# A change to a kernel

A Trainium2 kernel in raw Bass. Each change is traced through the code before it is run; then its result is given, and at the end why.

## The inputs

From the reference program:

~~~python
kernel_name = 'mk_conv_seq_d4_conv_nhwc768_r2_ee526c'
~~~

The reference program's inputs, by name, type and shape:

~~~text
x: float32 [2, 64, 64, 384]
L0_conv_w1: float32 [2, 8, 48, 48]
L0_conv_b1: float32 [2, 8, 48]
L0_conv_w2: float32 [2, 8, 48, 48]
L0_conv_b2: float32 [2, 8, 48]
L1_conv_ln1_g: float32 [384]
L1_conv_ln1_b: float32 [384]
L1_conv_ln2_g: float32 [384]
L1_conv_ln2_b: float32 [384]
L1_conv_w1: float32 [2, 8, 48, 48]
L1_conv_b1: float32 [2, 8, 48]
L1_conv_w2: float32 [2, 8, 48, 48]
L1_conv_b2: float32 [2, 8, 48]
L1_conv_mlp_w1: float32 [384, 1536]
L1_conv_mlp_b1: float32 [1536]
L1_conv_mlp_w2: float32 [1536, 384]
L1_conv_mlp_b2: float32 [384]
L2_conv_w1r: float32 [48, 48]
L2_conv_w1i: float32 [48, 48]
L2_conv_b1: float32 [48, 2]
L2_conv_w2r: float32 [48, 48]
L2_conv_w2i: float32 [48, 48]
L2_conv_b2: float32 [48, 2]
L3_conv_w1: float32 [8, 48, 48, 2]
L3_conv_b1: float32 [8, 48, 2]
L3_conv_w2: float32 [8, 48, 48, 2]
L3_conv_b2: float32 [8, 48, 2]
~~~

## The kernel

This version passes the check below. Parts that the changes do not touch are left out, as marked.

~~~python
from contextlib import ExitStack
import concourse.bass as bass
from concourse import mybir
ALU = mybir.AluOpType
ACT = mybir.ActivationFunctionType
F32 = mybir.dt.float32
F32R = mybir.dt.float32r
P = 128
BATCH, SIDE, CHANNELS = 2, 64, 384
BLOCKS, BLOCK = 8, 48
PAIR = 2 * BLOCK
PAIRS = CHANNELS // PAIR
ROWPAIRS = SIDE * SIDE // P
CHUNK = 4
CHUNKS = ROWPAIRS // CHUNK
HALF = SIDE // 2
HIDDEN = 4 * CHANNELS
KC, HC = CHANNELS // P, HIDDEN // P
TOKENS = 4 * P
TILES = BATCH * SIDE * SIDE // TOKENS
LAG = 2
WPART = 2 * CHANNELS
WPARTS = KC * HIDDEN // WPART
LAMBDA = 0.01
ONE_ROW = PAIR
ONE_GELU = 8.0
LN_EPS = 1e-5
(C_D1, C_ID, C_D2, C_D2A, C_D2B, C_D5, C_D6) = [P * n for n in range(7)]
C_D5P, C_D5P0, C_SIGN = 7 * P, 9 * P, 11 * P
C_COLS = C_SIGN + 5
ROWS = PAIR + 1
SECOND, BIAS = ROWS, ROWS + PAIR
W_COLS = BIAS + 1
HALVES = 2
HALF_CHUNKS = CHUNKS // HALVES
W_STEPS = 8
STAGES = 6
POST_SKEW = 2
POST_STEPS = CHUNKS + POST_SKEW
POST_BESIDE = (((), (2,)), ((3,), (4, 5)), ((6,), (7,)), ((8, 9), ()))
F1_BESIDE = ((0,), (1,), (2, 3), (4, 5, 6), (7,))
class Layer:
    def __init__(self, index, kh, forward, inverse, act, shrink, norm, chain_base):
        self.index, self.kh = index, kh
        self.forward, self.inverse = forward, inverse
        self.act, self.shrink, self.norm = act, shrink, norm
# ... lines 47 to 59 left out
        self.units = index * 2 * PAIRS
# ... lines 61 to 64 left out
def iterate(engine, count, body):
    body(0, False)
    with engine.Fori(1, count - 1) as i:
        body(i, False)
    body(count - 1, True)
def first_of(i):
    return isinstance(i, int) and i == 0
def wait_past(engine, semaphore, value):
    if not isinstance(value, int) or value > 0:
        engine.wait_ge(semaphore, value)
def make_layers():
    layers, base = [], 0
    for index, (kh, fwd, inv, act, shrink, norm) in enumerate([
            (SIDE, 1.0, 1.0 / (SIDE * SIDE), ACT.Relu, True, False),
            (HALF, 1.0 / SIDE, 1.0 / SIDE, ACT.Gelu, False, True),
            (SIDE, 1.0 / SIDE, 1.0 / SIDE, ACT.Relu, True, False),
            (SIDE, 1.0 / SIDE, 1.0 / SIDE, ACT.Relu, True, False)]):
        layers.append(Layer(index, kh, fwd, inv, act, shrink, norm, base))
        base += 2 * PAIRS * layers[-1].n
        if index > 1:
            layers[-1].skip = 2 * PAIRS * layers[1].n
    return layers
def build(nc, x, consts, spectral, ln1, lncol_in, cols, w1, w2, b2, out):
    layers = make_layers()
    with ExitStack() as ctx:
        def sb(name, shape):
            return ctx.enter_context(nc.sbuf_tensor(name, shape, F32))
        def sbr(name, shape):
            return ctx.enter_context(nc.sbuf_tensor(name, shape, F32R))
        def sem(name):
            return ctx.enter_context(nc.semaphore(name))
        after = [nc.dram_tensor(f"after_{n}", (BATCH, SIDE * SIDE, CHANNELS), F32).ap() for n in range(4)]
        layer_in = [x, after[0], after[2], after[3]]
        layer_out = [after[0], after[1], after[3], out]
        UNIT = ROWPAIRS * PAIR
# ... lines 100 to 112 left out
        d6h, d6l = sbr("d6h", [P, P]), sbr("d6l", [P, P])
        w1h, w1l = sbr("w1h", [P, KC * HIDDEN]), sbr("w1l", [P, KC * HIDDEN])
        w2h, w2l = sbr("w2h", [P, KC * HIDDEN]), sbr("w2l", [P, KC * HIDDEN])
        with ExitStack() as scope:
            def sb(name, shape, dtype=F32):
                return scope.enter_context(nc.sbuf_tensor(name, shape, dtype))
            with nc.sbuf_tensor("wraw", [P, WPART], F32) as wraw, \
                    nc.sbuf_tensor("st", [P, BATCH * ROWPAIRS, PAIRS, 6], F32) as st:
# ... lines 121 to 127 left out
            with nc.sbuf_tensor("zf", [P, 2, 2, 2 * P], F32) as zf:
# ... lines 129 to 134 left out
            vth, vtl = sb("vth", [P, 2, CHUNK * PAIR], F32R), sb("vtl", [P, 2, CHUNK * PAIR], F32R)
# ... lines 136 to 139 left out
        with ExitStack() as scope:
            def sb(name, shape, dtype=F32):
                return scope.enter_context(nc.sbuf_tensor(name, shape, dtype))
# ... lines 143 to 151 left out
        ps = ctx.enter_context(nc.psum_tensor("ps", [P, 8, 512], F32))
        T_BANK, F2_BANK, T2_BANK, M1_BANK, M2_BANK, F5_BANK = range(6)
        F1_BANKS = (6, 7)
        TT_BANKS = (6, M1_BANK, 7, 6, M1_BANK, 7, 6, 7)
        F6_BANKS = (M2_BANK, F5_BANK)
# ... lines 157 to 162 left out
        f1_done, t_done, f2_done, m1_done = sem("f1_done"), sem("t_done"), sem("f2_done"), sem("m1_done")
        m2_done, f5_done, tt_done, f6_done = sem("m2_done"), sem("f5_done"), sem("tt_done"), sem("f6_done")
        y_ready, z_ready, zf_ready, h_ready = sem("y_ready"), sem("z_ready"), sem("zf_ready"), sem("h_ready")
        zf_low = sem("zf_low")
        clamped, u_ready, v_ready = sem("clamped"), sem("u_ready"), sem("v_ready")
        vt_high, vt_low, res_ready = sem("vt_high"), sem("vt_low"), sem("res_ready")
        t2_done, zs_ready = sem("t2_done"), sem("zs_ready")
        gcol_ready, shifted = sem("gcol_ready"), sem("shifted")
        centred, gained, ln_step, sum_ready = sem("centred"), sem("gained"), sem("ln_step"), sem("sum_ready")
        st_done, mv_ready, rs_step, rstd_ready = sem("st_done"), sem("mv_ready"), sem("rs_step"), sem("rstd_ready")
        wpart_loaded, wpart_high, wpart_low = sem("wpart_loaded"), sem("wpart_high"), sem("wpart_low")
        m_loaded = [sem("m_loaded0"), sem("m_loaded1")]
        m_stored = [sem("m_stored0"), sem("m_stored1")]
        st2_done, mv2_ready, rs2_step, rstd2_ready = sem("st2_done"), sem("mv2_ready"), sem("rs2_step"), sem("rstd2_ready")
        xh_ready, skip_ready = sem("xh_ready"), sem("skip_ready")
        turned, mt_ready, mt_high, mt_low = sem("turned"), sem("mt_ready"), sem("mt_high"), sem("mt_low")
        mm1_done, g_ready, g_high, g_low = sem("mm1_done"), sem("g_ready"), sem("g_high"), sem("g_low")
        mm2_done, om_ready = sem("mm2_done"), sem("om_ready")
        def basis(col, width=P):
            return const[:, col:col + width]
        def wpart(first, second, n):
            m = n % WPARTS
            return (first if n < WPARTS else second)[:, m * WPART:(m + 1) * WPART]
        ident = basis(C_ID)
        SPLIT_STEPS = {6 + n: n for n in range(WPARTS)}
        TURN_AT = 8
        def unit_view(a, b, i):
            return a[b].rearrange("(r p) c -> p r c", p=P)[:, :, bass.ds(i * PAIR, PAIR)]
        def half_view(a, b, i, part):
            n = ROWPAIRS // HALVES
            return unit_view(a, b, i)[:, part * n:(part + 1) * n]
        def half_buffer(t, part):
            n = UNIT // HALVES
            return t[:, part * n:(part + 1) * n].rearrange("p (r c) -> p r c", c=PAIR)
        def tile_view(a, n):
            return a.rearrange("b (n j p) c -> p (b n) j c", p=P, j=4)[:, bass.ds(n, 1)].rearrange("p o j c -> p (o j) c")
        block = ctx.enter_context(nc.Block())
        @block.sync
        def _(sp):
            sp.dma_start(const[:, 0:C_D2], consts[:, 0:C_D2]).then_inc(s_first, 16)
            def load_weights(L, i):
                sp.dma_start(wstage[0:ROWS, :, :],
                             spectral[L.index].rearrange("(g k) p n -> p g k n", k=2)[:, bass.ds(i, 1)]
                             .rearrange("p o k n -> p (o k) n")).then_inc(w_loaded, 16)
            def load_half(L, b, i, part):
                sp.dma_start(half_buffer(xs[b], part),
                             half_view(layer_in[L.index], b, i, part)).then_inc(x_loaded[b][part], 16)
            def spectral_layer(L, loaded, following):
                if not loaded:
                    for part in range(HALVES):
                        load_half(L, 0, 0, part)
                    sp.dma_start(const[:, C_D2:], consts[:, C_D2:]).then_inc(s_const, 16)
                    load_weights(L, 0)
                    for part in range(HALVES):
                        load_half(L, 1, 0, part)
                if L.index == 0:
                    split_loads(0)
                def body(i, last):
                    if not last or following:
                        sp.wait_ge(w_ready, W_STEPS * (PAIRS * L.index + 1) + i * W_STEPS)
                        load_weights(following if last else L, 0 if last else i + 1)
                    for b in range(BATCH):
                        if L.index == 1 and last and b == 1:
                            for part in range(HALVES):
                                sp.wait_ge(stored[0][part], 16 * PAIRS * (L.index + 1))
                            for r in range(2):
                                sp.dma_start(xm[:, r], tile_view(after[1], r)).then_inc(m_loaded[r], 16)
                        for part in range(HALVES):
                            sp.wait_ge(res_ready, CHUNKS * (L.units + b) + HALF_CHUNKS * (part + 1) + i * (2 * CHUNKS))
                            sp.dma_start(half_view(layer_out[L.index], b, i, part),
                                         half_buffer(res[:, b], part)).then_inc(stored[b][part], 16)
                            if not last:
                                load_half(L, b, i + 1, part)
                            elif following:
                                sp.wait_ge(stored[b][part], 16 * (PAIRS * L.index + 1))
                                load_half(following, b, 0, part)
                        if L.index == 0 and first_of(i) and b == 0:
                            split_loads(1)
                iterate(sp, PAIRS, body)
# ... lines 242 to 256 left out
            def token_mlp_moves():
# ... lines 258 to 260 left out
                def body(i, last):
                    for r in range(2):
                        if last and r == 1:
                            for n in range(2):
                                sp.wait_ge(m_stored[n], 16 * TILES // (2 * BATCH))
                            for part in range(HALVES):
                                load_half(layers[2], 0, 0, part)
                            load_weights(layers[2], 0)
                        sp.wait_ge(om_ready, 4 * (r + 1) + i * 8)
                        sp.dma_start(tile_view(after[2], 2 * i + r), om[:, r]).then_inc(m_stored[r], 16)
                        if not last:
                            sp.dma_start(xm[:, r], tile_view(after[1], 2 * i + (2 + r))).then_inc(m_loaded[r], 16)
                iterate(sp, TILES // 2, body)
                for r in range(2):
# ... lines 275 to 286 left out
        def _(pe):
            pe.wait_ge(s_first, 16)
            def f1(L, b, i, k):
                if L.norm:
                    pe.wait_ge(centred, CHUNKS * b + k + 1 + i * (2 * CHUNKS))
                    src = res[:, b]
                else:
                    if k % HALF_CHUNKS == 0:
                        pe.wait_ge(x_loaded[b][k // HALF_CHUNKS], 16 * (PAIRS * L.index + 1) + i * 16)
                    src = xs[b]
                if k >= 2:
                    pe.wait_ge(y_ready, CHUNKS * (L.units + b) + k - 1 + i * (2 * CHUNKS))
                for j in range(CHUNK):
                    r = CHUNK * k + j
                    mm = pe.matmul(ps[0:PAIR, F1_BANKS[k % 2], j * P:(j + 1) * P],
                                   src[:, r * PAIR:(r + 1) * PAIR], basis(C_D1), start=True, stop=True)
                mm.then_inc(f1_done, 1)
            def post(L, b, i, t, beside):
                base = CHUNKS * (L.units + b)
                if t == 0:
                    pe.wait_ge(v_ready, L.chain + (b + 1) * L.n + i * (2 * L.n))
                    if beside:
                        pe.wait_ge(y_ready, base + 2 * CHUNKS - 1 + i * (2 * CHUNKS))
                k = t - POST_SKEW
                if k >= 0:
                    pe.wait_ge(vt_low, base + k + 1 + i * (2 * CHUNKS))
                    if k >= 2:
                        pe.wait_ge(res_ready, base + k - 1 + i * (2 * CHUNKS))
                    for m, (d, data) in enumerate([(d6h, vth), (d6h, vtl), (d6l, vth)]):
                        mm = pe.matmul(ps[:, F6_BANKS[k % 2], 0:CHUNK * PAIR], d[:, :], data[:, k % 2, :],
                                       start=m == 0, stop=m == 2)
                    mm.then_inc(f6_done, 1)
                if t < CHUNKS:
                    for j in range(CHUNK):
                        r = 2 * (CHUNK * t + j)
                        mm = pe.transpose(ps[:, TT_BANKS[t], j * PAIR:(j + 1) * PAIR],
                                          v[0:PAIR, r:r + 2].rearrange("p a b c -> p (a b c)"),
                                          ident[0:PAIR, 0:PAIR])
                    mm.then_inc(tt_done, 1)
            def turn(r, i, k):
                if k == 0:
                    pe.wait_ge(xh_ready, 4 * (r + 1) + i * 8)
                if k >= 2:
                    pe.wait_ge(mt_ready, KC * r + k - 1 + i * (2 * KC))
                for j in range(4):
                    mm = pe.transpose(ps[:, TURN_BANKS[k % 2], j * P:(j + 1) * P],
                                      xh[:, r, j, k * P:(k + 1) * P], ident)
                mm.then_inc(turned, 1)
            def chain(L, b, i, before, after):
                done = L.chain + b * L.n
                step = 2 * L.n
                if before:
                    before_done = CHUNKS * (before[0].units + before[1] + 1)
                    for p in range(POST_SKEW):
                        post(*before, p, True)
                for t in range(L.n + STAGES - 1):
                    k = t - 5
                    if 0 <= k < L.n:
                        pe.wait_ge(u_ready, done + k + 1 + i * step)
                        if k == 0 and before:
                            pe.wait_ge(res_ready, before_done + before[2] * (2 * CHUNKS))
                        if k >= 1:
                            pe.wait_ge(v_ready, done + k + i * step)
                        for half, pos, col, width, to, first, final in L.groups[k][4]:
                            mm = pe.matmul(ps[0:PAIR, F5_BANK, to:to + width],
                                           u[:, k % 2, half, pos * PAIR:(pos + 1) * PAIR],
                                           basis(col, width), start=first, stop=final)
                        mm.then_inc(f5_done, 1)
                    k = t - 4
                    if 0 <= k < L.n:
                        pe.wait_ge(h_ready, 2 * (done + k + 1) + i * (2 * step))
                        if k == 0 and before:
                            pe.wait_ge(res_ready, before_done - 1 + before[2] * (2 * CHUNKS))
                        npos = L.groups[k][2]
                        to = ps[:, M2_BANK, 0:npos * 2 * PAIR].rearrange("p (a q n c) -> p a q n c", a=2, q=npos, n=2)
                        for pos in range(npos):
                            for n in range(2):
                                mm = pe.matmul(to[:, :, pos, n], h[0:ROWS, k % 2, n, pos * P:(pos + 1) * P],
                                               w[0:ROWS, n, SECOND:BIAS].rearrange("p (a c) -> p a c", a=2),
                                               start=True, stop=True)
                        mm.then_inc(m2_done, 1)
                    k = t - 3
                    if 0 <= k < L.n:
# ... lines 370 to 373 left out
                        if k == 0 and b == 0:
                            pe.wait_ge(w_ready, W_STEPS * (PAIRS * L.index + 1) + i * W_STEPS)
                        width = L.groups[k][2] * P
                        for n in range(2):
                            to = ps[0:ROWS, M1_BANK, n * 2 * P:n * 2 * P + width]
                            parts = [(wh, zfh), (wh, zfl), (wl, zfh)] if L.split else [(w, zf)]
                            for m, (weight, data) in enumerate(parts):
                                mm = pe.matmul(to, weight[0:PAIR, n, 0:ROWS], data[0:PAIR, k % 2, n, 0:width],
                                               start=m == 0, stop=m == len(parts) - 1)
                        mm.then_inc(m1_done, 1)
                    k = t - 2
                    if 0 <= k < L.n:
                        pe.wait_ge(zs_ready, done + k + 1 + i * step)
                        for pos in range(L.groups[k][2]):
                            for n in range(2):
                                at, to = (2 * pos + n) * PAIR, (2 * n + pos) * P
                                mm = pe.transpose(ps[0:PAIR, T2_BANK, to:to + P], zs[:, k % 2, at:at + PAIR], ident)
                        mm.then_inc(t2_done, 1)
                    k = t - 1
                    if 0 <= k < L.n:
# ... lines 394 to 397 left out
                        for ri in range(2):
                            for p0, rows, col, slots in L.groups[k][3]:
                                stop = slots[-1] + 1
                                by = slots[1] - slots[0] if len(slots) > 1 else 1
                                mm = pe.matmul(to[p0:p0 + rows, :, :, ri], basis(col + ri * SIDE, rows),
                                               src[:, slots[0]:stop:by], start=True, stop=True)
                        mm.then_inc(f2_done, 1)
                    if before and t < len(POST_BESIDE):
                        for p in POST_BESIDE[t][0]:
                            post(*before, p, True)
                    k = t
                    if k < L.n:
                        if k == 0:
                            if L.norm:
                                pe.wait_ge(shifted, b + 1 + i * 2)
                            else:
                                pe.wait_ge(y_ready, CHUNKS * (L.units + b + 1) + i * (2 * CHUNKS))
                        s0, slots = L.groups[k][0:2]
                        for j in range(slots):
                            mm = pe.transpose(ps[:, T_BANK, j * PAIR:(j + 1) * PAIR],
                                              y[0:PAIR, s0 + j].rearrange("p a b -> p (a b)"),
                                              ident[0:PAIR, 0:PAIR])
                        mm.then_inc(t_done, 1)
                    if before and t < len(POST_BESIDE):
                        for p in POST_BESIDE[t][1]:
                            post(*before, p, True)
                    if after and t >= L.n:
                        for p in F1_BESIDE[t - L.n]:
                            f1(*after, p)
                    if L.norm and not after and 0 <= t - L.n - 1 < KC:
                        turn(0, 0, t - L.n - 1)
            def spectral_layer(L, previous, following):
                if not previous:
                    for k in range(CHUNKS):
                        f1(L, 0, 0, k)
                    if L.index > 0:
                        pe.wait_ge(om_ready, 4 * TILES)
                    else:
                        pe.wait_ge(s_const, 16)
                        pe.wait_ge(basis_low, 1)
                def body(i, last):
                    before = (previous, 1, PAIRS - 1) if first_of(i) else (L, 1, i - 1)
                    after = (L, 0, i + 1) if not last else (following, 0, 0)
                    chain(L, 0, i, before if before[0] else None, (L, 1, i))
                    chain(L, 1, i, (L, 0, i), after if after[0] else None)
                iterate(pe, PAIRS, body)
                if not following:
                    for t in range(POST_STEPS):
                        post(L, 1, PAIRS - 1, t, False)
            def token_mlp():
                def first(r, i, n):
                    if n == 0:
                        pe.wait_ge(mt_low, KC * (r + 1) + i * (2 * KC))
                    if n >= 2:
                        pe.wait_ge(g_ready, HC * r + n - 1 + i * (2 * HC))
                    for k in range(KC):
                        at = slice(k * HIDDEN + n * P, k * HIDDEN + (n + 1) * P)
                        for m, (a, b) in enumerate([(w1h, mth), (w1h, mtl), (w1l, mth)]):
                            mm = pe.matmul(ps[:, MM1_BANKS[n % 2], :], a[:, at], b[:, r, k, :],
                                           start=k == 0 and m == 0, stop=k == KC - 1 and m == 2)
                    mm.then_inc(mm1_done, 1)
                def second(r, i, n):
                    pe.wait_ge(g_low, HC * r + n + 1 + i * (2 * HC))
                    if n == 0:
                        wait_past(pe, om_ready, 4 * r + i * 8)
                    at = slice(n * CHANNELS, (n + 1) * CHANNELS)
                    for j in range(4):
                        part = slice(j * P, (j + 1) * P)
                        for m, (a, b) in enumerate([(gh, w2h), (gh, w2l), (gl, w2h)]):
                            mm = pe.matmul(ps[:, MM2_BANKS[j], 0:CHANNELS], a[:, n % 4, part], b[:, at],
                                           start=n == 0 and m == 0, stop=n == HC - 1 and m == 2)
                        if n == HC - 1:
                            mm.then_inc(mm2_done, 1)
                def tile(r, i, following):
                    for t in range(HC + LAG):
                        if t < HC:
                            first(r, i, t)
                        if 0 <= t - TURN_AT < KC and following:
                            turn(*following, t - TURN_AT)
                        if t >= LAG:
                            second(r, i, t - LAG)
                def body(i, last):
                    tile(0, i, (1, i))
                    tile(1, i, None if last else (0, i + 1))
                pe.wait_ge(res_ready, CHUNKS * layers[2].units)
                iterate(pe, TILES // 2, body)
            spectral_layer(layers[0], None, layers[1])
# ... lines 485 to 489 left out
        def _(act):
            def f1(L, b, i, k):
                act.wait_ge(f1_done, CHUNKS * (L.units + b) + k + 1 + i * (2 * CHUNKS))
                r = 2 * CHUNK * k
                to = y[0:PAIR].rearrange("p k a r -> p r a k")[:, r:r + 2 * CHUNK]
                src = ps[0:PAIR, F1_BANKS[k % 2], :].rearrange("p (r a k) -> p r a k", a=2, k=HALF)
                if not L.norm:
                    act.activation(to, src, ACT.Copy).then_inc(y_ready, 1)
                    return
                if k == 0 and b == 0:
                    act.wait_ge(gcol_ready, 1 + i)
                act.activation(to, src, ACT.Identity, scale=gcol[0:PAIR, 0:1]).then_inc(y_ready, 1)
                if k == CHUNKS - 1:
                    act.wait_ge(y_ready, CHUNKS * (L.units + b + 1) + i * (2 * CHUNKS))
                    act.activation(y[0:PAIR, 0, 0, :], y[0:PAIR, 0, 0, :], ACT.Identity,
                                   bias=gcol[0:PAIR, 1:2]).then_inc(shifted, 1)
            def post(L, b, i, t):
                if t < CHUNKS:
                    act.wait_ge(tt_done, CHUNKS * (L.units + b) + t + 1 + i * (2 * CHUNKS))
                    act.activation(vth[:, t % 2, :], ps[:, TT_BANKS[t], 0:CHUNK * PAIR],
                                   ACT.Copy).then_inc(vt_high, 1)
            def turn(r, i, k):
                act.wait_ge(turned, KC * r + k + 1 + i * (2 * KC))
                act.activation(mt[:, k, :], ps[:, TURN_BANKS[k % 2], :], ACT.Identity,
                               scale=colp[:, HC + k:HC + k + 1],
                               bias=colp[:, HC + KC + k:HC + KC + k + 1]).then_inc(mt_ready, 1)
            def chain(L, b, i, before, after):
                done = L.chain + b * L.n
                step = 2 * L.n
                if before:
                    for p in range(POST_SKEW):
                        post(*before, p)
                for t in range(L.n + STAGES - 1):
                    k = t - 5
                    if 0 <= k < L.n:
                        act.wait_ge(f5_done, done + k + 1 + i * step)
                        s0, slots = L.groups[k][0:2]
                        act.activation(v[0:PAIR].rearrange("p r a k -> p k a r")[:, s0:s0 + slots],
                                       ps[0:PAIR, F5_BANK, 0:slots * P].rearrange("p (k a r) -> p k a r", a=2, r=SIDE),
                                       ACT.Copy, scale=L.inverse).then_inc(v_ready, 1)
                    k = t - 3
                    if 0 <= k < L.n:
                        act.wait_ge(m1_done, done + k + 1 + i * step)
                        width = L.groups[k][2] * P
                        for n in range(2):
                            act.activation(h[0:ROWS, k % 2, n, 0:width],
                                           ps[0:ROWS, M1_BANK, n * 2 * P:n * 2 * P + width],
                                           L.act, bias=w[0:ROWS, n, BIAS:W_COLS]).then_inc(h_ready, 1)
                    k = t - 2
                    if 0 <= k < L.n:
                        act.wait_ge(t2_done, done + k + 1 + i * step)
                        width = L.groups[k][2] * P
                        act.activation((zfh if L.split else zf)[0:PAIR, k % 2, :, 0:width],
                                       ps[0:PAIR, T2_BANK, :].rearrange("p (n m) -> p n m", n=2)[:, :, 0:width],
                                       ACT.Copy).then_inc(zf_ready, 1)
                    if before and t < len(POST_BESIDE):
                        for p in POST_BESIDE[t][0]:
                            post(*before, p)
                    k = t
                    if k < L.n:
                        act.wait_ge(t_done, done + k + 1 + i * step)
                        n = L.groups[k][1] * PAIR
                        act.activation(z[:, k % 2, 0:n], ps[:, T_BANK, 0:n], ACT.Copy).then_inc(z_ready, 1)
                    if before and t < len(POST_BESIDE):
                        for p in POST_BESIDE[t][1]:
                            post(*before, p)
                    if after and t >= L.n:
                        for p in F1_BESIDE[t - L.n]:
                            f1(*after, p)
                    if L.norm and not after and 0 <= t - L.n - 1 < KC:
                        if t == L.n + 1:
                            act.wait_ge(s_wts, 48)
                        turn(0, 0, t - L.n - 1)
                    if L.index == 0 and first_of(i) and t in SPLIT_STEPS:
                        n = b * WPARTS + SPLIT_STEPS[t]
                        act.wait_ge(wpart_loaded, 16 * (n + 1))
                        act.activation(wpart(w1h, w2h, n), wraw[:, :], ACT.Copy).then_inc(wpart_high, 1)
            def spectral_layer(L, previous, following):
                if not previous:
                    for k in range(CHUNKS):
                        f1(L, 0, 0, k)
                def body(i, last):
                    before = (previous, 1, PAIRS - 1) if first_of(i) else (L, 1, i - 1)
                    after = (L, 0, i + 1) if not last else (following, 0, 0)
                    chain(L, 0, i, before if before[0] else None, (L, 1, i))
                    chain(L, 1, i, (L, 0, i), after if after[0] else None)
                iterate(act, PAIRS, body)
                if not following:
                    for t in range(POST_STEPS):
                        post(L, 1, PAIRS - 1, t)
            def token_mlp():
                def first(r, i, n):
                    act.wait_ge(mm1_done, HC * r + n + 1 + i * (2 * HC))
                    wait_past(act, g_low, HC * r + n - 1 + i * (2 * HC))
                    act.activation(g[:, n % 2, :], ps[:, MM1_BANKS[n % 2], :], ACT.Gelu,
                                   bias=colp[:, n:n + 1]).then_inc(g_ready, 1)
                    act.wait_ge(g_ready, HC * r + n + 1 + i * (2 * HC))
                    act.activation(gh[:, n % 4, :], g[:, n % 2, :], ACT.Copy).then_inc(g_high, 1)
                def tile(r, i, following):
                    for t in range(HC):
                        first(r, i, t)
                        if 0 <= t - TURN_AT < KC and following:
                            turn(*following, t - TURN_AT)
                def body(i, last):
                    tile(0, i, (1, i))
                    tile(1, i, None if last else (0, i + 1))
                act.wait_ge(res_ready, CHUNKS * layers[2].units)
                iterate(act, TILES // 2, body)
            spectral_layer(layers[0], None, layers[1])
# ... lines 599 to 603 left out
        def _(dve):
            dve.wait_ge(s_const, 16)
            dve.tensor_copy(d6h[:, :], basis(C_D6)).then_inc(basis_high, 1)
            dve.wait_ge(basis_high, 1)
            dve.tensor_tensor(d6l[:, :], basis(C_D6), d6h[:, :], ALU.subtract).then_inc(basis_low, 1)
            def chain(L, b, i, before, extra):
                done = L.chain + b * L.n
                step = 2 * L.n
                urgent = L.norm or isinstance(i, int) and i == PAIRS - 1
                shrunk = done - L.skip
                if before:
                    for p in range(POST_SKEW):
                        post(*before, p)
                for t in range(L.n + STAGES - 1):
                    k = t - 4
                    if 0 <= k < L.n:
                        dve.wait_ge(m2_done, done + k + 1 + i * step)
                        n = L.groups[k][2] * PAIR
                        if L.shrink:
                            dve.tensor_scalar(clamp[:, 0:2 * n], ps[:, M2_BANK, 0:2 * n], LAMBDA, -LAMBDA,
                                              ALU.min, ALU.max).then_inc(clamped, 1)
                            dve.wait_ge(clamped, shrunk + k + 1 + i * step)
                        for half in range(2):
                            rows = slice(half * SIDE, (half + 1) * SIDE)
                            for ri in range(2):
                                at = slice(ri * n, (ri + 1) * n)
                                to = u[ri * SIDE:(ri + 1) * SIDE, k % 2, half, 0:n]
                                if L.shrink:
                                    ins = dve.tensor_tensor(to, ps[rows, M2_BANK, at], clamp[rows, at], ALU.subtract)
                                else:
                                    ins = dve.tensor_copy(to, ps[rows, M2_BANK, at])
                        ins.then_inc(u_ready, 1)
                    k = t - 2
                    if 0 <= k < L.n and L.split:
                        dve.wait_ge(zf_ready, done + k + 1 + i * step)
                        width = L.groups[k][2] * P
                        dve.tensor_tensor(zfl[0:PAIR, k % 2, :, 0:width],
                                          ps[0:PAIR, T2_BANK, :].rearrange("p (n m) -> p n m", n=2)[:, :, 0:width],
                                          zfh[0:PAIR, k % 2, :, 0:width], ALU.subtract).then_inc(zf_low, 1)
                    k = t - 1
                    if 0 <= k < L.n:
                        dve.wait_ge(f2_done, done + k + 1 + i * step)
                        n = L.groups[k][2] * 2 * PAIR
                        dve.tensor_scalar(zs[:, k % 2, 0:n], ps[:, F2_BANK, 0:n],
                                          L.forward, None, ALU.mult).then_inc(zs_ready, 1)
                    if before and t < len(POST_BESIDE):
                        for p in POST_BESIDE[t][0] + POST_BESIDE[t][1]:
                            post(*before, p)
                    if before and before[0].index == 0:
                        now = {1: (0, 1), 2: (2, 3), 3: (4, 5), 4: (6, 7)} if urgent else {3 + k: (k,) for k in range(CHUNKS)}
                        for k in now.get(t, ()):
                            unit_statistics(*before[1:], k)
                    for work in extra.get(t, ()):
                        work()
            def split(n):
                dve.wait_ge(wpart_high, n + 1)
                dve.tensor_tensor(wpart(w1l, w2l, n), wraw[:, :], wpart(w1h, w2h, n),
                                  ALU.subtract).then_inc(wpart_low, 1)
            def aggregate(b, part):
                n = ROWPAIRS // HALVES
                dve.wait_ge(st_done, (2 * PAIRS - 1 + b) * ROWPAIRS)
                for r in range(b * ROWPAIRS + part * n, b * ROWPAIRS + (part + 1) * n):
                    dve.bn_aggr(mv[:, r, :], st[:, r].rearrange("p a b -> p (a b)")).then_inc(mv_ready, 1)
            def centre(b, i, k):
                if k % HALF_CHUNKS == 0:
                    part = k // HALF_CHUNKS
                    dve.wait_ge(x_loaded[b][part], 16 * (PAIRS + 1) + i * 16)
                    dve.wait_ge(stored[b][part], 16 * PAIRS + i * 16)
                if k == 0:
                    if first_of(i):
                        dve.wait_ge(mv_ready, (b + 1) * ROWPAIRS)
                        dve.wait_ge(rstd_ready, b + 1)
                for r in range(k * CHUNK, (k + 1) * CHUNK):
                    at, row = slice(r * PAIR, (r + 1) * PAIR), b * ROWPAIRS + r
                    ins = dve.tensor_scalar(res[:, b, at], xs[b][:, at], mv[:, row, 0:1], rstd[:, row:row + 1],
                                            ALU.subtract, ALU.mult)
                ins.then_inc(centred, 1)
            def post(L, b, i, t):
                base = CHUNKS * (L.units + b)
                k = t - POST_SKEW
                if k == 0:
                    if L.norm:
                        dve.wait_ge(sum_ready, b + 1 + i * 2)
                    else:
                        for part in range(HALVES):
                            dve.wait_ge(x_loaded[b][part], 16 * (PAIRS * L.index + 1) + i * 16)
                    if not L.norm and not (L.index == 0 and first_of(i)):
                        for part in range(HALVES):
                            dve.wait_ge(stored[b][part], 16 * PAIRS * L.index + i * 16)
                if k >= 0:
                    dve.wait_ge(f6_done, base + k + 1 + i * (2 * CHUNKS))
                    at = slice(k * CHUNK * PAIR, (k + 1) * CHUNK * PAIR)
                    dve.tensor_tensor(res[:, b, at], ps[:, F6_BANKS[k % 2], 0:CHUNK * PAIR], xs[b][:, at],
                                      ALU.add).then_inc(res_ready, 1)
                if t < CHUNKS:
                    dve.wait_ge(vt_high, base + t + 1 + i * (2 * CHUNKS))
                    dve.tensor_tensor(vtl[:, t % 2, :], ps[:, TT_BANKS[t], 0:CHUNK * PAIR], vth[:, t % 2, :],
                                      ALU.subtract).then_inc(vt_low, 1)
            def unit_statistics(b, i, k):
                dve.wait_ge(res_ready, CHUNKS * b + k + 1 + i * (2 * CHUNKS))
                for r in range(k * CHUNK, (k + 1) * CHUNK):
                    dve.bn_stats(st[:, b * ROWPAIRS + r, i if isinstance(i, int) else bass.ds(i, 1), :],
                                 res[:, b, r * PAIR:(r + 1) * PAIR]).then_inc(st_done, 1)
            def statistics(r, i):
                dve.wait_ge(m_loaded[r], 16 + i * 16)
                for j in range(4):
                    dve.bn_stats(stat[:, j, :], xm[:, r, j, :]).then_inc(st2_done, 1)
                dve.wait_ge(st2_done, 4 * (r + 1) + i * 8)
                dve.tensor_copy(counts[:, :], stat[:, :, 0])
                for j in range(4):
                    dve.bn_aggr(mv2[:, r, j, :], stat[:, j, :]).then_inc(mv2_ready, 1)
            def normalise(r, i):
                dve.wait_ge(mv2_ready, 4 * (r + 1) + i * 8)
                dve.wait_ge(rstd2_ready, r + 1 + i * 2)
                for j in range(4):
                    dve.tensor_scalar(xh[:, r, j, :], xm[:, r, j, :], mv2[:, r, j, 0:1], rstd2[:, r, j:j + 1],
                                      ALU.subtract, ALU.mult).then_inc(xh_ready, 1)
            def split_input(r, i, k):
                dve.wait_ge(mt_ready, KC * r + k + 1 + i * (2 * KC))
                dve.tensor_copy(mth[:, r, k, :], mt[:, k, :]).then_inc(mt_high, 1)
                dve.wait_ge(mt_high, KC * r + k + 1 + i * (2 * KC))
                dve.tensor_tensor(mtl[:, r, k, :], mt[:, k, :], mth[:, r, k, :],
                                  ALU.subtract).then_inc(mt_low, 1)
            def spectral_layer(L, previous, following):
                def centre_steps(b, i):
                    return {L.n - 1 + n: [lambda n=n: (centre(b, i, 2 * n), centre(b, i, 2 * n + 1))]
                            for n in range(CHUNKS // 2)}
                def body(i, last):
                    first, second = {}, {}
                    if L.index == 0 and first_of(i):
                        first = {t: [lambda n=n: split(n)] for t, n in SPLIT_STEPS.items()}
                        second = {t: [lambda n=n: split(WPARTS + n)] for t, n in SPLIT_STEPS.items()}
                    if L.norm:
                        first = centre_steps(1, i)
                        if first_of(i):
                            first.update({4 + part: [lambda part=part: aggregate(1, part)] for part in range(HALVES)})
                        if not last:
                            second = centre_steps(0, i + 1)
                        else:
                            second = {L.n - 2: [lambda: statistics(0, 0)], L.n: [lambda: normalise(0, 0)]}
                    if L.index == 0 and last:
                        second = centre_steps(0, 0)
                        second.update({4 + part: [lambda part=part: aggregate(0, part)] for part in range(HALVES)})
                    before = (previous, 1, PAIRS - 1) if first_of(i) else (L, 1, i - 1)
                    chain(L, 0, i, before if before[0] else None, first)
                    chain(L, 1, i, (L, 0, i), second)
                iterate(dve, PAIRS, body)
                if not following:
                    for t in range(POST_STEPS):
                        post(L, 1, PAIRS - 1, t)
                        if L.norm and t < KC:
                            split_input(0, 0, t)
            def token_mlp():
                def split_hidden(r, i, n):
                    dve.wait_ge(g_high, HC * r + n + 1 + i * (2 * HC))
                    dve.tensor_tensor(gl[:, n % 4, :], g[:, n % 2, :], gh[:, n % 4, :],
                                      ALU.subtract).then_inc(g_low, 1)
                def results(r, i):
                    if r == 0 and first_of(i):
                        for part in range(HALVES):
                            dve.wait_ge(stored[1][part], 16 * PAIRS * 2)
                    dve.wait_ge(skip_ready, r + 1 + i * 2)
                    wait_past(dve, m_stored[r], i * 16)
                    for j in range(4):
                        dve.wait_ge(mm2_done, 4 * r + j + 1 + i * 8)
                        dve.tensor_tensor(om[:, r, j, :], ps[:, MM2_BANKS[j], 0:CHANNELS], xm[:, r, j, :],
                                          ALU.add).then_inc(om_ready, 1)
                def tile(r, i, following):
                    for t in range(HC):
                        split_hidden(r, i, t)
                        if following:
                            if t == TURN_AT - 5:
                                statistics(*following)
                            if t == TURN_AT - 3:
                                normalise(*following)
                            if 0 <= t - TURN_AT < KC:
                                split_input(*following, t - TURN_AT)
                    results(r, i)
                def body(i, last):
                    tile(0, i, (1, i))
                    tile(1, i, None if last else (0, i + 1))
# ... lines 785 to 791 left out
        def _(pool):
# ... lines 793 to 795 left out
            def weights(L, i):
                pool.wait_ge(w_loaded, 16 * (PAIRS * L.index + 1) + i * 16)
                wait_past(pool, m2_done, L.chain + i * (2 * L.n))
                real = C_SIGN + (1 if L.act == ACT.Gelu else 0)
# ... lines 800 to 817 left out
                pool.tensor_copy(high[:, :, BLOCK:ROWS], src[0:PAIR, :, BLOCK:ROWS]).then_inc(w_ready, 1)
                pool.wait_ge(w_ready, W_STEPS * (PAIRS * L.index + 1) - 1 + i * W_STEPS)
                pool.tensor_tensor(wl[0:PAIR], to[0:PAIR, :, 0:ROWS], high, ALU.subtract).then_inc(w_ready, 1)
            def norm_columns(i):
                if not first_of(i):
                    pool.wait_ge(shifted, i * 2)
                pool.tensor_tensor(gcol[0:PAIR, :], lncol[0:PAIR, bass.ds(i, 1), :].rearrange("p o a -> p (o a)"),
                                   const[0:PAIR, C_SIGN + 3:C_SIGN + 5], ALU.mult).then_inc(gcol_ready, 1)
            def gain(b, i):
                rv = res[:, b, :].rearrange("p (r c) -> p r c", c=PAIR)
                gain = lnrow[:, 0:1, bass.ds(i * PAIR, PAIR)].to_broadcast([P, ROWPAIRS, PAIR])
                pool.wait_ge(f1_done, CHUNKS * (layers[1].units + b + 1) + i * (2 * CHUNKS))
                pool.tensor_tensor(rv, rv, gain, ALU.mult).then_inc(gained, 1)
            def residual(b, i):
                xv = xs[b][:, :].rearrange("p (r c) -> p r c", c=PAIR)
                rv = res[:, b, :].rearrange("p (r c) -> p r c", c=PAIR)
                shift = lnrow[:, 1:2, bass.ds(i * PAIR, PAIR)].to_broadcast([P, ROWPAIRS, PAIR])
                pool.wait_ge(gained, b + 1 + i * 2)
                pool.tensor_tensor(xv, xv, rv, ALU.add).then_inc(ln_step, 1)
                pool.wait_ge(ln_step, b + 1 + i * 2)
                pool.tensor_tensor(xv, xv, shift, ALU.add).then_inc(sum_ready, 1)
            def spectral_layer(L, previous, following):
                def body(i, last):
                    if L.norm:
                        gain(1, i)
                        residual(1, i)
                    if not last:
                        if L.norm:
                            norm_columns(i + 1)
                        weights(L, i + 1)
                        if L.norm:
                            gain(0, i + 1)
                            residual(0, i + 1)
                    elif following:
                        if following.norm:
                            pool.wait_ge(s_wts, 48)
                            norm_columns(0)
                            root(0)
                        weights(following, 0)
                        if following.norm:
                            gain(0, 0)
                            root(1)
                            residual(0, 0)
                if not previous:
                    weights(L, 0)
                iterate(pool, PAIRS, body)
            def root(b):
                at = slice(b * ROWPAIRS, (b + 1) * ROWPAIRS)
                pool.wait_ge(mv_ready, (b + 1) * ROWPAIRS)
                pool.tensor_tensor(rstd[:, at], mv[:, at, 1], eps[:, :].to_broadcast([P, ROWPAIRS]), ALU.add).then_inc(rs_step, 1)
                pool.wait_ge(rs_step, 3 + b)
                pool.tensor_tensor(rstd[:, at], rstd[:, at], power[:, :].to_broadcast([P, ROWPAIRS]), ALU.pow).then_inc(rstd_ready, 1)
            def token_mlp():
                def root2(r, i):
                    pool.wait_ge(mv2_ready, 4 * (r + 1) + i * 8)
                    pool.tensor_tensor(rstd2[:, r, :], mv2[:, r, :, 1], eps[:, :].to_broadcast([P, 4]), ALU.add).then_inc(rs2_step, 1)
                    pool.wait_ge(rs2_step, r + 1 + i * 2)
                    pool.tensor_tensor(rstd2[:, r, :], rstd2[:, r, :], power[:, :].to_broadcast([P, 4]), ALU.pow).then_inc(rstd2_ready, 1)
                    pool.wait_ge(s_wts, 64)
                    pool.wait_ge(xh_ready, 4 * (r + 1) + i * 8)
                    pool.tensor_tensor(xm[:, r], xm[:, r], b2row[:, :].unsqueeze(1).to_broadcast([P, 4, CHANNELS]),
                                       ALU.add).then_inc(skip_ready, 1)
# ... lines 880 to 887 left out
def host_constants():
# ... lines 889 to 902 left out
    d5a = np.block([[c, o], [-s, o]])
    def pair(first):
        m = np.zeros((2, 2, HALF, 2, 2 * SIDE))
        for slot, d in enumerate((first, d5)):
            m[:, slot, :, slot, :] = d.reshape(2, SIDE, 2 * SIDE)[:, :HALF]
        return m.reshape(P, 4 * SIDE)
# ... lines 909 to 914 left out
def pack_spectral(w1, b1, w2, b2, one):
    import numpy as np
    t = np.zeros((BLOCKS, ROWS, W_COLS), np.float32)
    for row in range(2):
        rows = slice(row * BLOCK, (row + 1) * BLOCK)
        for to in range(2):
            t[:, rows, to * BLOCK:(to + 1) * BLOCK] = w1[row ^ to]
            t[:, rows, SECOND + to * BLOCK:SECOND + (to + 1) * BLOCK] = w2[row ^ to]
        t[:, ONE_ROW, SECOND + row * BLOCK:SECOND + (row + 1) * BLOCK] = b2[row]
        t[:, rows, BIAS] = b1[row]
    t[:, ONE_ROW, BIAS] = one
    return t
def kernel(**inputs):
# ... lines 928 to 931 left out
    def all_blocks(t):
        return np.broadcast_to(t, (BLOCKS,) + t.shape)
# ... lines 934 to 956 left out
    args = [nc.dram_tensor(k, t.shape, mybir.dt.from_np(t.dtype), kind="ExternalInput").ap() for k, t in arrays.items()]
    out = nc.dram_tensor("out", (BATCH, SIDE * SIDE, CHANNELS), F32, kind="ExternalOutput").ap()
# ... lines 959 to 962 left out
~~~

## The check

Each version is built for the chip and then run in the instruction-level simulator with its race detector on. The run must end, and the outputs must be finite and agree with the reference within bounds. A version can fail by a data race, a semaphore race, a deadlock, NaN or inf, wrong values, a read of memory that it has not written, or a refusal by the build. The simulator fills memory that was never written with NaN and refuses most reads of bytes that still belong to an earlier tile. The race detector takes semaphore waits and drains, with what follows from them, as order. Queue order serves between TensorE's matmuls and transposes, except in the row-tile case below; on another engine it does not order a compute instruction's write after an earlier compute instruction's read, whatever the distance. It also counts as data races, when nothing orders them, two engines on one PSUM bank and 32-partition quadrant, reads included; two matmuls from different row tiles of one tiling mode into one bank and quadrant; and two Pool instructions in which different Q7 cores both read or both write the same 16 partitions, the cores being counted from each operand's start partition. A wait on an engine's compute instruction covers its earlier compute instructions. Most reads of SBUF or PSUM bytes last written under another tensor's name are refused, padding included.

## Change 1, to the kernel above

~~~diff
--- before.py
+++ after.py
@@ -185,6 +185,7 @@
             return (first if n < WPARTS else second)[:, m * WPART:(m + 1) * WPART]
         ident = basis(C_ID)
         SPLIT_STEPS = {6 + n: n for n in range(WPARTS)}
+        AGGREGATE_AT = (6, 4)
         TURN_AT = 8
         def unit_view(a, b, i):
             return a[b].rearrange("(r p) c -> p r c", p=P)[:, :, bass.ds(i * PAIR, PAIR)]
@@ -307,22 +308,28 @@
                     pe.wait_ge(v_ready, L.chain + (b + 1) * L.n + i * (2 * L.n))
                     if beside:
                         pe.wait_ge(y_ready, base + 2 * CHUNKS - 1 + i * (2 * CHUNKS))
-                k = t - POST_SKEW
-                if k >= 0:
-                    pe.wait_ge(vt_low, base + k + 1 + i * (2 * CHUNKS))
-                    if k >= 2:
-                        pe.wait_ge(res_ready, base + k - 1 + i * (2 * CHUNKS))
-                    for m, (d, data) in enumerate([(d6h, vth), (d6h, vtl), (d6l, vth)]):
-                        mm = pe.matmul(ps[:, F6_BANKS[k % 2], 0:CHUNK * PAIR], d[:, :], data[:, k % 2, :],
-                                       start=m == 0, stop=m == 2)
-                    mm.then_inc(f6_done, 1)
-                if t < CHUNKS:
-                    for j in range(CHUNK):
-                        r = 2 * (CHUNK * t + j)
-                        mm = pe.transpose(ps[:, TT_BANKS[t], j * PAIR:(j + 1) * PAIR],
-                                          v[0:PAIR, r:r + 2].rearrange("p a b c -> p (a b c)"),
-                                          ident[0:PAIR, 0:PAIR])
-                    mm.then_inc(tt_done, 1)
+                    elif L.norm:
+                        pe.wait_ge(mt_ready, KC)
+                def to_frequencies():
+                    if t < CHUNKS:
+                        for j in range(CHUNK):
+                            r = 2 * (CHUNK * t + j)
+                            mm = pe.transpose(ps[:, TT_BANKS[t], j * PAIR:(j + 1) * PAIR],
+                                              v[0:PAIR, r:r + 2].rearrange("p a b c -> p (a b c)"),
+                                              ident[0:PAIR, 0:PAIR])
+                        mm.then_inc(tt_done, 1)
+                def to_columns():
+                    k = t - POST_SKEW
+                    if k >= 0:
+                        pe.wait_ge(vt_low, base + k + 1 + i * (2 * CHUNKS))
+                        if k >= 2:
+                            pe.wait_ge(res_ready, base + k - 1 + i * (2 * CHUNKS))
+                        for m, (d, data) in enumerate([(d6h, vth), (d6h, vtl), (d6l, vth)]):
+                            mm = pe.matmul(ps[:, F6_BANKS[k % 2], 0:CHUNK * PAIR], d[:, :], data[:, k % 2, :],
+                                           start=m == 0, stop=m == 2)
+                        mm.then_inc(f6_done, 1)
+                for part in (to_frequencies, to_columns) if t == POST_SKEW else (to_columns, to_frequencies):
+                    part()
             def turn(r, i, k):
                 if k == 0:
                     pe.wait_ge(xh_ready, 4 * (r + 1) + i * 8)
@@ -424,8 +431,8 @@
                     if after and t >= L.n:
                         for p in F1_BESIDE[t - L.n]:
                             f1(*after, p)
-                    if L.norm and not after and 0 <= t - L.n - 1 < KC:
-                        turn(0, 0, t - L.n - 1)
+                    if L.norm and not after and 0 <= t - L.n - 2 < KC:
+                        turn(0, 0, t - L.n - 2)
             def spectral_layer(L, previous, following):
                 if not previous:
                     for k in range(CHUNKS):
@@ -506,6 +513,8 @@
             def post(L, b, i, t):
                 if t < CHUNKS:
                     act.wait_ge(tt_done, CHUNKS * (L.units + b) + t + 1 + i * (2 * CHUNKS))
+                    if t >= 2:
+                        act.wait_ge(f6_done, CHUNKS * (L.units + b) + t - 1 + i * (2 * CHUNKS))
                     act.activation(vth[:, t % 2, :], ps[:, TT_BANKS[t], 0:CHUNK * PAIR],
                                    ACT.Copy).then_inc(vt_high, 1)
             def turn(r, i, k):
@@ -556,10 +565,10 @@
                     if after and t >= L.n:
                         for p in F1_BESIDE[t - L.n]:
                             f1(*after, p)
-                    if L.norm and not after and 0 <= t - L.n - 1 < KC:
-                        if t == L.n + 1:
+                    if L.norm and not after and 0 <= t - L.n - 2 < KC:
+                        if t == L.n + 2:
                             act.wait_ge(s_wts, 48)
-                        turn(0, 0, t - L.n - 1)
+                        turn(0, 0, t - L.n - 2)
                     if L.index == 0 and first_of(i) and t in SPLIT_STEPS:
                         n = b * WPARTS + SPLIT_STEPS[t]
                         act.wait_ge(wpart_loaded, 16 * (n + 1))
@@ -650,7 +659,7 @@
                         for p in POST_BESIDE[t][0] + POST_BESIDE[t][1]:
                             post(*before, p)
                     if before and before[0].index == 0:
-                        now = {1: (0, 1), 2: (2, 3), 3: (4, 5), 4: (6, 7)} if urgent else {3 + k: (k,) for k in range(CHUNKS)}
+                        now = {AGGREGATE_AT[L.index] - 3 + n: (2 * n, 2 * n + 1) for n in range(4)} if urgent else {3 + k: (k,) for k in range(CHUNKS)}
                         for k in now.get(t, ()):
                             unit_statistics(*before[1:], k)
                     for work in extra.get(t, ()):
@@ -736,14 +745,14 @@
                     if L.norm:
                         first = centre_steps(1, i)
                         if first_of(i):
-                            first.update({4 + part: [lambda part=part: aggregate(1, part)] for part in range(HALVES)})
+                            first[AGGREGATE_AT[1]] = [lambda part=part: aggregate(1, part) for part in range(HALVES)]
                         if not last:
                             second = centre_steps(0, i + 1)
                         else:
-                            second = {L.n - 2: [lambda: statistics(0, 0)], L.n: [lambda: normalise(0, 0)]}
+                            second = {L.n - 1: [lambda: statistics(0, 0)], L.n + 1: [lambda: normalise(0, 0)]}
                     if L.index == 0 and last:
                         second = centre_steps(0, 0)
-                        second.update({4 + part: [lambda part=part: aggregate(0, part)] for part in range(HALVES)})
+                        second[AGGREGATE_AT[0]] = [lambda part=part: aggregate(0, part) for part in range(HALVES)]
                     before = (previous, 1, PAIRS - 1) if first_of(i) else (L, 1, i - 1)
                     chain(L, 0, i, before if before[0] else None, first)
                     chain(L, 1, i, (L, 0, i), second)
~~~

### Trace

1. The hunks in order:
 - New `AGGREGATE_AT = (6, 4)`.
 - PE `post`: split into `to_frequencies` (TT banks, `tt_done`) and `to_columns` (F6 banks, `f6_done`). Their order flips at t == 2. A wait `mt_ready >= KC` is added when not beside and `L.norm`.
 - PE and ACT `turn`: one step later (offset 2), with the `s_wts` wait moved alongside.
 - ACT `post`: new `f6_done` wait from t = 2, guarding `vth`.
 - DVE `unit_statistics`: urgent steps come from `AGGREGATE_AT` (`st`, `st_done`).
 - DVE dictionaries: `aggregate` sits in one entry; `statistics` and `normalise` move one step later (`stat`, `mv2`, `xh`).

2. PE `post` control flow. The `elif L.norm` pairs with `if beside:` inside `if t == 0`. The two closures run at once in the `for part in` loop, so t and base are the current ones. t = 0 and 1 run only transposes; t = 2 runs transposes, then k = 0; t = 3 runs k = 1, then transposes; t = 9 runs only k = 7. Counts per post remain 8 for `tt_done` and 8 for `f6_done`.

3. Does the flip remove an order that `vth` relied on? Before, tt_done for t followed the matmul k = t-2 on PE, and the Trainium skill states that MATMULs complete in program order. At t = 2 that no longer holds. ACT writes `vth[:, 0, :]` at t = 2, and matmul k = 0 reads it. The added wait is `f6_done >= base + 1`, exactly k = 0. At t = 3 it is base + 2, k = 1; at t = 7 it is base + 6, k = 5. Each is the last reader of slot t % 2. DVE's read of the same slot is covered because k = 0 waits `vt_low >= base + 1`. At t = 0 and 1 there is no new wait, but tt_done still follows the earlier post's k = 6 and 7. The `vth` slots stay ordered.

4. `vtl` slot 0 at t = 2: DVE waits `f6_done` for k = 0 in the same call, ahead of the subtract. The flip does not touch that.

5. Can the new ACT wait close a cycle? ACT at t = 2 needs f6 k = 0. PE issues it right after the t = 2 transposes, needing `vt_low` base + 1, which DVE gives in post t = 0 from `vt_high` t = 0, already issued by ACT. ACT at t = 3 needs k = 1, issued before PE's t = 3 transposes, needing vt_low base + 2 from DVE's t = 1. For t = 4, k = 2 needs vt_low base + 3 and `res_ready` base + 1; DVE gives both at t = 2, after ACT's t = 2. Each need points to an earlier step. In chain step 0, PE issues the T-bank transposes before post 2, and ACT takes t_done before post 2, so the lists agree too.

6. Transposes t = 2 write bank 7 and no longer follow the `vt_low` wait. Who read bank 7 last? Beside another chain it is f1 k = 7 of that chain. The t = 0 wait, `y_ready` base + 15, reaches only k = 6. But post 2 lies in `POST_BESIDE[0][1]`, after the chain's own k = 0 wait: `y_ready >= CHUNKS * (L.units + b + 1)`, all eight chunks, or `shifted`, which ACT raises after the same count. Bank 7 is free by then, including across a layer change, since the units continue.

7. Bank 7 when not beside. In layer 3 the last f1 was consumed before the chain, and the previous TT t = 7 was covered by k = 7's `vt_low` wait. In layer 1 the `turn` transposes come between; TURN_BANKS is in left-out lines. The new wait `mt_ready >= 3` at t = 0 means ACT has evacuated all three turn banks, whichever they are. ACT issues its turns inside the chain, before its posts, so this wait is reachable.

8. The other TT banks: t = 3 reuses bank 6 of t = 0, after k = 1 waits base + 2; t = 4 reuses M1 after base + 3; t = 5 reuses 7 after base + 4; t = 7 reuses 7 of t = 5 after base + 6. These orders are unaltered.

9. `turn` at steps L.n + 2 to L.n + 4; the loop ends at L.n + 4, so all three run. ACT's test `t == L.n + 2` meets its first turn. DVE does `normalise` at L.n + 1, after work needing only m2_done that PE issues at L.n + 1. PE's turn at L.n + 2 then finds xh_ready = 4. `rstd2_ready` comes from Pool's `root2`, after `residual(1, last)`, whose f1_done was reached before this chain. `statistics` at L.n - 1 waits m_loaded[0], whose store came from posts finished by step 3. No cycle shows.

10. Do the dictionary keys collide? `second[6]` would replace a centre step if L.n - 1 were 6 in layer 0. `__init__` is partly left out, but F5 places slots * 128 fp32 columns in one bank, so a group has at most 4 slots. Layer 0 has the full kh = 64 and `v` has 32 slots, giving L.n >= 8. Centre steps start at 7 or later, so key 6 is free. `first[4]` uses a key that the passing version also used, now without key 5. The lambdas bind `part` by default argument, so both halves run.

11. Statistics steps. In layer 0 on the last unit they run at 3, 4, 5, 6 with chunk pairs (0,1) to (6,7). Posts have finished k = 7 at step 3. `now` runs before `extra`, so at step 6 all 7 * 32 = 224 `st_done` are issued before `aggregate(0)` waits for 224. Layer 1 uses 1 to 4; posts give k = 0 at step 0, 3 at step 1, 5 at step 2, 7 at step 3, enough for pairs at each step. `aggregate(1)` waits 256 at step 4. `centre` overwrites `res` only from L.n - 1, and the DVE wait on st_done lies in between.

12. Pool: `root(0)` needs mv_ready 32 from step 6, and `centre(0,0)` at step 7 or later needs rstd_ready 1; `weights(following, 0)` comes after. `root(1)` needs 64 from layer 1 step 4. Both precede their users. Does `zf` share bytes with `st`? If it does, ACT's first `zf` write follows f1_done, centred and mv_ready, thus after aggregate(0). `aggregate(1)` did not move later, and its 4096-byte extent could reach only early b = 0 rows beyond `wraw`.

13. Weighing: no fault was followed to the end. The riskiest access is the t = 2 `vth` write after the flip, closed by `act.wait_ge(f6_done, CHUNKS * (L.units + b) + t - 1 + i * (2 * CHUNKS))`; next is bank 7, closed by the chain's `y_ready` wait and by `mt_ready >= KC`. The residual doubt is the left-out allocations. The forecast is a pass.

Verdict before the run: it passes the check (chance of passing: 90 in 100).

### Result

The version passed the check.

## Why change 1 passed

A near version failed with a data race:

~~~text
PsumBankConflict: PSUM bank conflict (core 0): PE WRITE(ps) and the earlier Activation READ(ps) both use PSUM bank 6, partitions 0-31, and nothing orders them: the earlier instruction is Activation instruction #951 and engine PE is only synchronized with Activation instructions through #950.
Prior Instruction I-13760 : ACT Activation wait:S[turned]>=3 out=[dt.float32@mt_set+1024:[[1536, 128], [1, 512]]] in=[dt.float32@ps_set+3072:[[4096, 128], [1, 512]], dt.float32@colp_set+17:[[18, 128], [1, 1]], dt.float32@colp_set+14:[[18, 128], [1, 1]], 0] func=ActivationFunctionType.Identity  update:S[mt_ready]++1
[cut]
~~~

From that version to this one:

~~~diff
--- before.py
+++ after.py
@@ -309,4 +309,6 @@
                     if beside:
                         pe.wait_ge(y_ready, base + 2 * CHUNKS - 1 + i * (2 * CHUNKS))
+                    elif L.norm:
+                        pe.wait_ge(mt_ready, KC)
                 def to_frequencies():
                     if t < CHUNKS:
~~~

The weak place is the end of layer 1, where the last `post` runs with `beside` false. ACT's `turn` reads bank `TURN_BANKS[k % 2]`, and `post` at t = 0 transposes into `TT_BANKS[0]`, bank 6. In the kernel before the change, the third `turn` came at step L.n + 3. The last `v_ready` increment comes at L.n + 4, so PE's `v_ready` wait covered every turn read, since a wait on an engine's compute instruction covers its earlier compute instructions.

The change moves `turn` one step later. The third one now sits at L.n + 4, behind the `v` activation in the same step, and the `v_ready` wait stops one short. The line `pe.wait_ge(mt_ready, KC)` replaces that cover: KC is 3, and the third turn raises `mt_ready` to 3.

The near version lacks only this `elif`. Its message shows ACT #951, waiting `turned` >= 3, reading `ps_set+3072` (3072 / 512 = bank 6), with PE synchronized only through #950, likely that `v` activation. The PE write is likely the first t = 0 transpose; the printed part of the message does not name it. The deciding rule is in the message and the skill page: two engines on one bank and quadrant need order, reads included.

On a chip. No chip run of this version is shown, and a pass in the simulator leaves that open.

The trace in hindsight. The forecast was right. Step 7 decided it: it tied the `turn` transposes to the final post and closed them with `mt_ready >= 3`. It did not note that the one-step move had taken the third read out of the `v_ready` cover, and it looked first at bank 7 where the near run hit bank 6. Step 7 is false in "all three turn banks": `TURN_BANKS[k % 2]` gives two banks over three turns. The numbers of the turn banks rested on left-out lines; the message puts the third turn in bank 6. Step 10's group count, step 9's call of `root2` and step 12's overlap of `zf` with `st` also rest on unseen lines. The pass settles these doubts for the simulator only.

To carry over. When work is moved a step later on an engine, check each wait that covered it only because a later instruction on that engine raised the semaphore. Here `v_ready` covered all the `turn` reads until the third moved behind its last increment.
